# A change to a kernel

A Trainium2 kernel in raw Bass. Each change is traced through the code before it is run; then its result is given, and at the end why.

## The inputs

From the reference program:

~~~python
kernel_name = 'mk_sandwich_d2_jaxref_r8_893c63'
~~~

The reference program's inputs, by name, type and shape:

~~~text
L0_attn_x: float32 [4, 512, 256]
L0_attn_A_log: float32 [256, 16]
L0_attn_D: float32 [256]
L0_attn_W_xproj: float32 [96, 256]
L0_attn_W_dt: float32 [256, 64]
L0_attn_b_dt: float32 [256]
L0_ffn_gamma: float32 [256]
L0_ffn_beta: float32 [256]
L0_ffn_weight: float32 [256, 256]
L0_ffn_bias: float32 [256]
L0_ffn_alpha: float32 [256]
L1_attn_W_delta: float32 [256, 128]
L1_attn_W_dt: float32 [128, 256]
L1_attn_b_dt: float32 [256]
L1_attn_W_B: float32 [256, 16]
L1_attn_W_C: float32 [256, 16]
L1_attn_A_log: float32 [256, 16]
L1_attn_D: float32 [256]
L1_ffn_gate_w: float32 [16, 256]
L1_ffn_w1: float32 [16, 176, 256]
L1_ffn_w2: float32 [16, 256, 176]
L1_ffn_w3: float32 [16, 176, 256]
L1_ffn_sw1: float32 [352, 256]
L1_ffn_sw2: float32 [256, 352]
L1_ffn_sw3: float32 [352, 256]
~~~

## The kernel

This version passes the check below. Parts that the changes do not touch are left out, as marked.

~~~python
import concourse.bass as bass
from concourse import mybir
from contextlib import ExitStack
F32 = mybir.dt.float32
BF16 = mybir.dt.bfloat16
U32 = mybir.dt.uint32
ALU = mybir.AluOpType
ACT = mybir.ActivationFunctionType
AX = mybir.AxisListType
P = 128
D = 256
H = D // P
BATCH, SEQ = 4, 512
T = BATCH * SEQ
C = T // P
CQ = 4
Q = C // CQ
N = 16
RANK = (64, 128)
E = 16
ES = 18
INTER = 176
IR = INTER - P
EPS = 1e-5
UNITS = N * H
STEPS = BATCH * N
STATE_RING, ABAR_RING, CREP_RING, V_RING, B_RING = 8, 4, 4, 4, 4
TILES = 2 * T // P + E - 1
LOADS = 4
AHEAD = 2
SUM_LAG = 6
SHARED_FIRST = 10
ZERO_TILES = 2
def sandwich_kernel(nc, x, eye, a_log, d_skip, w_in, w_dt, b_dt, gamma, beta, weight, bias, alpha,
                    gate_wt, upper, counts, w13, w2, c_rows, x_sorted, y_sorted, out):
    ctx = ExitStack()
    with ctx:
        def sb(name, shape, dt=F32):
            return ctx.enter_context(nc.sbuf_tensor(name, shape, dt))
        def sem(name):
            return ctx.enter_context(nc.semaphore(name))
        X = sb("residual", [P, C, D])
        tok_a = sb("tok_a", [P, C, D])
        feat_a = sb("feat_a", [P, H, T])
        arena = sb("arena", [P, 3 * H * T // 1])
        dtT = arena[:, 0:H * T].rearrange("p (h t) -> p h t", h=H)
        uT = arena[:, H * T:2 * H * T].rearrange("p (h t) -> p h t", h=H)
        state = arena[:, 2 * H * T:2 * H * T + STATE_RING * SEQ].rearrange("p (r t) -> p r t", r=STATE_RING)
        w2a = arena[:, 0:ES * D].rearrange("p (e d) -> p e d", e=ES)
        w2b = arena[0:IR, ES * D:2 * ES * D].rearrange("p (e d) -> p e d", e=ES)
        yT = uT
        ring_end = 2 * CREP_RING * SEQ
        rings = sb("rings", [P, ring_end + 2 * T])
        crep = rings[:, 0:CREP_RING * SEQ].rearrange("p (r t) -> p r t", r=CREP_RING)
        abar = rings[:, CREP_RING * SEQ:(CREP_RING + ABAR_RING) * SEQ].rearrange("p (r t) -> p r t", r=ABAR_RING)
        bcT = rings[0:2 * N, ring_end:ring_end + T]
        v_ring = rings[:, ring_end:ring_end + V_RING * CQ * D].rearrange("p (r c d) -> p r c d", r=V_RING, c=CQ)
        dtpT = rings[:, ring_end + T:ring_end + 2 * T]
        f_moe = rings[:, 0:C * D].rearrange("p (c d) -> p c d", c=C)
        tile_x = rings[:, C * D:C * D + LOADS * D].rearrange("p (r d) -> p r d", r=LOADS)
        tile_y = rings[:, C * D + LOADS * D:C * D + 2 * LOADS * D].rearrange("p (r d) -> p r d", r=LOADS)
        tile_xT = rings[:, C * D + 2 * LOADS * D:C * D + (2 * LOADS + 2) * D]\
            .rearrange("p (r h t) -> p r h t", r=2, h=H)
        w13_sb = sb("w13_sb", [P, H, ES, 2 * INTER])
        ident = sb("ident", [P, P])
        b_tok = sb("b_tok", [P, C, N])
        ident_bf = sb("ident_bf", [P, P], BF16)
# ... lines 68 to 84 left out
        not_first = counts_sb[:, 2 * E + TILES:]
        route = arena[:, 2 * ES * D:]
        cut = [0]
        def part(*shape):
            size = 1
            for n in shape:
                size *= n
            view = route[:, cut[0]:cut[0] + size]
            cut[0] += size
            return view.rearrange("p (a b) -> p a b", a=shape[0])
# ... lines 95 to 106 left out
        y_k = [tok_a, w13_sb[:, 0].rearrange("p e i -> p (e i)")[:, 0:C * D].rearrange("p (c d) -> p c d", c=C)]
        st6 = sb("st6", [P, C, 6])
        mom = sb("mom", [P, C, 2])
        std = sb("std", [P, C])
        rstd, shift = sb("rstd", [P, C]), sb("shift", [P, C])
        eps_sb = sb("eps_sb", [P, 1])
        probs = sb("probs", [P, C, E])
        row = sb("row", [P, C])
        top8 = sb("top8", [P, C, 8])
        top8i = sb("top8i", [P, C, 8], U32)
        top2 = sb("top2", [P, C, 2])
        silu = sb("silu", [P, 2, INTER])
        gated = sb("gated", [P, 2, INTER])
        gatedT = sb("gatedT", [P, 2, 2, P])
        early = w13_sb[:, :, :, :].rearrange("p h e i -> p (h e i)")
        f_tok = [early[:, 0:C * D].rearrange("p (c d) -> p c d", c=C),
                 rings[:, ring_end:ring_end + C * D].rearrange("p (c d) -> p c d", c=C)]
        a_signT = early[:, C * D:3 * C * D // 2].bitcast(BF16).rearrange("p (h t) -> p h t", h=H)
        w_buf = early[:, 2 * C * D:3 * C * D].rearrange("p (h t) -> p h t", h=H)
        bank = [ctx.enter_context(nc.psum_tensor(f"bank{i}", [P, 512], F32)) for i in range(8)]
        ysum = bank[4:6]
        ysum_of = [bank[4:6], bank[6:8]]
        work = bank[6:8]
        logits = [b[:, 0:CQ * E].rearrange("p (c e) -> p c e", c=CQ) for b in bank[2:2 + Q]]
        ld_ident, ld_ffn, ld_gate, ld_w13, ld_w2, stored = (
            sem(n) for n in ("ld_ident", "ld_ffn", "ld_gate", "ld_w13", "ld_w2", "stored"))
        ld_x = [sem(f"ld_x{q}") for q in range(Q)]
        ld_ssm = [sem(f"ld_ssm{l}") for l in range(2)]
# ... lines 135 to 163 left out
        gate_ready, sm_in, sm_out = sem("gate_ready"), sem("sm_in"), sem("sm_out")
        up_ready, silu_ready, gated_ready, gT_ready, gT_copied, moe_ready, moe_copied = (
            sem(n) for n in ("up_ready", "silu_ready", "gated_ready", "gT_ready", "gT_copied", "moe_ready", "moe_copied"))
        onehot_ready, prefix_ready, slots_ready, experts_ready = (
            sem(n) for n in ("onehot_ready", "prefix_ready", "slots_ready", "experts_ready"))
        zeros_ready, sorted_zeroed, sorted_ready = sem("zeros_ready"), sem("sorted_zeroed"), sem("sorted_ready")
        x_loaded = [sem(f"x_loaded{k}") for k in range(LOADS)]
        y_stored = [sem(f"y_stored{k}") for k in range(LOADS)]
        xt_ready, xt_copied, tup_ready, tsilu_ready, tgated_ready, tgT_ready, tgT_copied, ty_ready, ty_copied = (
            sem(n) for n in ("xt_ready", "xt_copied", "tup_ready", "tsilu_ready", "tgated_ready", "tgT_ready",
                             "tgT_copied", "ty_ready", "ty_copied"))
        y_gathered = [sem(f"y_gathered{c}") for c in range(C)]
        out_ready = sem("out_ready")
        into_ssm = ["x_stat", "x_norm", "turn", "proj", "pre", "err"]
        softplus = ["log", "dt", "u_turn"]
        out_of_ssm = ["y_turn", "y_stat", "y_add"]
        ffn = ["f_stat", "g_stat", "f_norm", "f_turn", "f_mm", "f_back", "r_stat", "r_add"]
        routing = ["x_stat", "x_norm", "turn", "gate", "softmax", "pick"]
        combine = [("gates", 3), ("m_add", 0), ("gates", 5), ("m_add", 1), ("gates", C - SHARED_FIRST),
                   ("m_stat", 0), ("m_stat", 1), ("m_add", 2), ("m_norm", 0), ("m_stat", 2), ("m_norm", 1),
                   ("m_add", 3), ("m_out", 0), ("m_stat", 3), ("m_norm", 2), ("m_out", 1), ("m_norm", 3),
                   ("m_out", 2), ("m_out", 3)]
        def norm_of(name, l):
            return {"y_add": (f_tok[l - 1], f_tok[l - 1], y_normed), "f_norm": (tok_a, X, g_normed),
                    "r_add": (f_tok[0], f_tok[0], r_normed), "m_norm": (f_moe, f_moe, m_normed)}[name]
        block = ctx.enter_context(nc.Block())
        @block.sync
        def _(sp):
            for q in range(Q):
                g = slice(q * CQ, (q + 1) * CQ)
                sp.dma_start(X[:, g, :], x.rearrange("(c p) d -> p c d", p=P)[:, g, :]).then_inc(ld_x[q], 16)
                if q == 0:
                    sp.dma_start(ident[:, :], eye).then_inc(ld_ident, 16)
            for l in range(2):
                for dst, src in ((a_sb[l], a_log[l]), (dskip_sb[l], d_skip[l]), (bdt_sb[l], b_dt[l])):
                    view = src.rearrange("(h p) n -> p h n", p=P) if dst is a_sb[l] else src
                    sp.dma_start(dst[:], view).then_inc(ld_ssm[l], 16)
                sp.dma_start(win_sb[l][:, :, :], w_in[l].rearrange("(h p) r -> p h r", p=P)).then_inc(ld_ssm[l], 16)
                sp.dma_start(wdt_sb[l][:, :], w_dt[l]).then_inc(ld_ssm[l], 16)
            sp.dma_start(fw_sb[:, :, :], weight.rearrange("(h p) d -> p h d", p=P)).then_inc(ld_ffn, 16)
            for dst, src in ((gamma_sb, gamma), (beta_sb, beta), (bias_sb, bias), (alpha_sb, alpha)):
                sp.dma_start(dst[:, :], src).then_inc(ld_ffn, 16)
            sp.dma_start(gatew_sb[:, :, :], gate_wt.rearrange("(h p) e -> p h e", p=P)).then_inc(ld_gate, 16)
            sp.dma_start(upper_sb[:, :], upper).then_inc(ld_gate, 16)
            sp.dma_start(counts_sb[:, :], counts.partition_broadcast(P)).then_inc(ld_gate, 16)
            x_tiles = x_sorted.rearrange("(t p) d -> t p d", p=P)
            y_tiles = y_sorted.rearrange("(t p) d -> t p d", p=P)
            def store_c(l):
                for q in range(Q):
                    t = slice(q * SEQ, (q + 1) * SEQ)
                    sp.wait_ge(bc_copied, l * Q + q + 1)
                    sp.dma_start(c_rows[l][:, t], bcT[N:2 * N, t]).then_inc(c_stored[q], 16)
            def load_c(l, s):
                b, n = s // N, s % N
                if n == 0:
                    sp.wait_ge(c_stored[b], 16 * (l + 1))
                if s >= CREP_RING or l:
                    sp.wait_ge(hc_ready, l * BATCH * UNITS + H * (s + 1 - CREP_RING))
                sp.dma_start(crep[:, s % CREP_RING, :], c_rows[l][n, b * SEQ:(b + 1) * SEQ].partition_broadcast(P))\
                  .then_inc(crep_loaded[s % CREP_RING], 16)
            store_c(0)
            sp.wait_ge(zeros_ready, 1)
            for s in range(STEPS):
                load_c(0, s)
                lo, hi = s * TILES // STEPS, (s + 1) * TILES // STEPS
                if hi > lo:
                    sp.dma_start(x_tiles[lo:hi].rearrange("t p d -> (t p) d"), zeros[:, :]).then_inc(sorted_zeroed, 16)
            store_c(1)
            for s in range(STEPS):
                load_c(1, s)
                if s == 0:
                    sp.wait_ge(dt_ready, 2 * BATCH * H)
                if s % 2 == 0:
                    for e in range(s // 2 * ES // (STEPS // 2), (s // 2 + 1) * ES // (STEPS // 2)):
                        sp.dma_start(w13_sb[:, :, e, :], w13[e].rearrange("(h p) i -> p h i", p=P)).then_inc(ld_w13, 16)
            sp.wait_ge(ytr_copied, 2 * Q * H)
            sp.dma_start(w2a, w2[:, 0:P, :].rearrange("e p d -> p e d")).then_inc(ld_w2, 16)
            sp.dma_start(w2b, w2[:, P:INTER, :].rearrange("e p d -> p e d")).then_inc(ld_w2, 16)
            sp.wait_ge(sorted_ready, 16 * 2 * C)
            def tile_load(at, i):
                if i >= LOADS:
                    sp.wait_ge(xt_ready, at(i - LOADS + 1))
                sp.dma_start(tile_x[:, i % LOADS, :], x_tiles[at.slice(i)].rearrange("t p d -> (t p) d"))\
                  .then_inc(x_loaded[i % LOADS], 16)
            def tile_store(at, i):
                sp.wait_ge(ty_copied, at(i + 1))
                sp.dma_start(y_tiles[at.slice(i)].rearrange("t p d -> (t p) d"), tile_y[:, i % LOADS, :])\
                  .then_inc(y_stored[i % LOADS], 16)
            lead = LOADS + 3
            rounds = (TILES - lead) // LOADS
# ... lines 254 to 268 left out
        def _(dve):
# ... lines 270 to 272 left out
            def done(ins, times=1):
                steps[0] += times
                return ins.then_inc(dve_done, 1)
            def settle():
                dve.wait_ge(dve_done, steps[0])
            def stat(src, q, ready=None, count=0, each=1):
                for c in range(q * CQ, (q + 1) * CQ):
                    j = c - q * CQ
                    if ready is not None and j % each == 0:
                        dve.wait_ge(ready, count + j // each + 1)
                    done(dve.bn_stats(st6[:, c, :], src[:, c, :]))
                settle()
                for c in range(q * CQ, (q + 1) * CQ):
                    ins = dve.bn_aggr(mom[:, c, :], st6[:, c, :])
                ins.then_inc(var_ready, 1)
                norms[0] += 1
                stat_of[q] = norms[0]
# ... lines 290 to 302 left out
            def stage(name, q, l):
# ... lines 304 to 332 left out
                elif name == "dt":
# ... lines 334 to 337 left out
                    for h in range(H - 1):
                        dve.wait_ge(dt_ready, k * H + h + 1)
                        dve.tensor_tensor(uT[:, h, t], dtT[:, h, t], feat_a[:, h, t], ALU.mult).then_inc(u0_ready, 1)
                elif name == "y_stat":
                    stat(f_tok[l - 1], q, ytr_copied, ((l - 1) * Q + q) * 2, 2)
# ... lines 343 to 396 left out
            def ssm_weights(l):
                dve.wait_ge(ld_ssm[l], 80)
                dve.wait_ge(a_exp_ready, l + 1)
                dve.tensor_scalar(a_sb[l][:, :, :], a_sb[l][:, :, :], -1.0, None, ALU.mult).then_inc(a_ready, 1)
            def b_columns(l):
                dve.wait_ge(btok_ready, l + 1)
                dve.tensor_copy(b_tok[:, :, :], bank[0][:, :].rearrange("p (c k) -> p c k", c=C)[:, :, 0:N])\
                   .then_inc(btok_copied, 1)
            def input_part(l, s):
                b, n = s // N, s % N
                if s >= V_RING:
                    dve.wait_ge(b_ready, l * BATCH * UNITS + H * (s + 1 - V_RING))
                c = b * CQ + CQ - 1
                dve.tensor_scalar(v_ring[:, s % V_RING, CQ - 1, :], tok_a[:, c, :], b_tok[:, c, n:n + 1], None, ALU.mult)\
                   .then_inc(v_dve_ready, 1)
            def y_out(l, b):
                dve.wait_ge(state_free, l * BATCH * UNITS + (b + 1) * UNITS)
                for h in range(H):
                    t = slice(b * SEQ, (b + 1) * SEQ)
                    dve.scalar_tensor_tensor(yT[:, h, t], feat_a[:, h, t], dskip_sb[l][:, h:h + 1], ysum_of[b % 2][h][:, :],
                                             ALU.mult, ALU.add).then_inc(ysum_free, 1)
            def scan(l):
# ... lines 419 to 425 left out
                for s in range(STEPS):
                    for h in range(H):
# ... lines 428 to 432 left out
                        dve.tensor_tensor_scan(state[:, u % STATE_RING, :], abar[:, u % ABAR_RING, :], bank[u % B_RING][:, :],
                                               0.0, ALU.mult, ALU.add).then_inc(h_ready, 1)
                        if h == 0 and s % 2 == 0 and s + AHEAD < STEPS:
                            input_part(l, s + AHEAD)
                    if s >= N and s % N == 2:
                        y_out(l, s // N - 1)
                y_out(l, BATCH - 1)
# ... lines 440 to 444 left out
            dve.wait_ge(ld_ident, 16)
            dve.tensor_copy(ident_bf[:, :], ident[:, :]).then_inc(fsign_in, 1)
            ssm_weights(0)
            b_columns(0)
# ... lines 449 to 463 left out
            for name, q in in_turn(out_of_ssm + ffn + into_ssm):
                stage(name, q, 1)
            b_columns(1)
            for name, q in in_turn(softplus):
                stage(name, q, 1)
            scan(1)
            for name, q in in_turn(out_of_ssm + routing):
                stage(name, q, 2)
            shared_done = [0]
            def shared_gates(n):
                for i in range(shared_done[0], shared_done[0] + n):
                    dve.wait_ge(silu_ready, i + 1)
                    dve.tensor_tensor(gated[:, i % 2, :], silu[:, i % 2, :], bank[i % 2][:, INTER:2 * INTER],
                                      ALU.mult).then_inc(gated_ready, 1)
                shared_done[0] += n
            dve.wait_ge(prefix_ready, 1)
            done(dve.tensor_copy(chunk_count, work[1][:, 0:C * E].rearrange("p (c e) -> p e c", c=C)))
            settle()
            done(dve.tensor_tensor_scan(chunk_end.rearrange("p e c -> p (e c)"), not_first,
                                        chunk_count.rearrange("p e c -> p (e c)"), 0.0, ALU.mult, ALU.add))
            shared_gates(2)
            settle()
            done(dve.tensor_tensor(more_rows, chunk_end[:, :, C - 1:C].to_broadcast([P, E, E]),
                                   iota_rows.unsqueeze(1).to_broadcast([P, E, E]), ALU.is_gt))
            settle()
# ... lines 489 to 508 left out
            shared_gates(2)
            done(dve.tensor_tensor(past_end, tile_end[:, :].unsqueeze(1).to_broadcast([P, TILES, E]),
                                   iota_tile.unsqueeze(2).to_broadcast([P, TILES, E]), ALU.is_le))
            settle()
            done(dve.tensor_reduce(tile_ef[:, :], past_end, AX.X, ALU.add))
            settle()
            dve.tensor_scalar(tile_e[:, :], tile_ef[:, :], float(E - 1), None, ALU.min).then_inc(experts_ready, 1)
            def tile_in(at, i):
                dve.wait_ge(xt_ready, at(i + 1))
                dve.tensor_copy(tile_xT[:, i % 2].rearrange("p h t -> p (h t)"), work[i % 2][:, 0:D]).then_inc(xt_copied, 1)
            def tile_gate(at, i):
                dve.wait_ge(tsilu_ready, at(i + 1))
                dve.tensor_tensor(gated[:, i % 2, :], silu[:, i % 2, :], bank[i % 2][:, INTER:2 * INTER],
                                  ALU.mult).then_inc(tgated_ready, 1)
            def tile_out(at, i):
                if i >= LOADS:
                    dve.wait_ge(y_stored[i % LOADS], at.stored(i))
                dve.wait_ge(ty_ready, at(i + 1))
                dve.tensor_copy(tile_y[:, i % LOADS, :], ysum[i % 2][:, 0:D]).then_inc(ty_copied, 1)
            def tile_step(at, i):
                if i >= 0:
                    tile_gate(at, i)
                if i + 2 < TILES:
                    tile_in(at, i + 2)
                if i >= 1:
                    tile_out(at, i - 1)
            shared_gates(2 * SHARED_FIRST - shared_done[0])
            run_tiles(dve, tile_step)
            tile_out(Tile(), TILES - 1)
            for name, q in combine:
                if name == "gates":
                    shared_gates(2 * (SHARED_FIRST + q) - shared_done[0])
                elif name == "m_add":
                    dve.wait_ge(moe_copied, (q + 1) * CQ)
                    for j in range(CQ + 1):
                        for k, c in ((0, q * CQ + j), (1, q * CQ + j - 1)):
                            if not 0 <= c - q * CQ < CQ:
                                continue
                            if k == 0:
                                dve.wait_ge(y_gathered[c], 16 * 2)
                            else:
                                dve.wait_ge(dve_done, steps[0] - (j < CQ))
                            done(dve.scalar_tensor_tensor(f_moe[:, c, :], y_k[k][:, c, :], top8[:, c, k:k + 1],
                                                          f_moe[:, c, :], ALU.mult, ALU.add))
                    settle()
                elif name == "m_stat":
                    stat(f_moe, q)
                elif name == "m_norm":
                    scale(name, q)
                else:
                    for c in range(q * CQ, (q + 1) * CQ, 2):
                        dve.wait_ge(m_normed, c + 2)
                        dve.tensor_tensor(X[:, c:c + 2, :], X[:, c:c + 2, :], f_moe[:, c:c + 2, :], ALU.add).then_inc(out_ready, 1)
        @block.scalar
        def _(act):
            roots, norms = [0], [0]
            def root(q):
                g = slice(q * CQ, (q + 1) * CQ)
                roots[0] += 1
                act.wait_ge(var_ready, roots[0])
                act.activation(std[:, g], mom[:, g, 1], ACT.Sqrt, bias=eps_sb[:, 0:1]).then_inc(std_ready, 1)
            def normalise(name, q, l):
                norms[0] += 1
                act.wait_ge(scale_ready, norms[0])
                dst, src, signal = norm_of(name, l)
                for c in range(q * CQ, (q + 1) * CQ):
                    act.activation(dst[:, c, :], src[:, c, :], ACT.Identity, scale=rstd[:, c:c + 1], bias=shift[:, c:c + 1])\
                       .then_inc(signal, 1)
            def stage(name, q, l):
                g = slice(q * CQ, (q + 1) * CQ)
                t = slice(q * SEQ, (q + 1) * SEQ)
                k = l * Q + q
                if name in ("x_stat", "y_stat", "f_stat", "g_stat", "r_stat", "m_stat"):
                    root(q)
                elif name in ("y_add", "f_norm", "r_add", "m_norm"):
                    normalise(name, q, l)
                elif name == "turn":
                    for h in range(H):
                        act.wait_ge(tr_ready, k * H + h + 1)
                        act.activation(feat_a[:, h, t], work[h][:, :], ACT.Copy).then_inc(tr_copied, 1)
                elif name == "proj":
                    act.wait_ge(proj_ready, 2 * k + 1)
                    act.activation(dtpT[0:RANK[l], t], bank[0][0:RANK[l], :], ACT.Copy).then_inc(proj_copied, 1)
                    act.wait_ge(proj_ready, 2 * k + 2)
                    act.activation(bcT[:, t], bank[1][0:2 * N, :], ACT.Copy).then_inc(bc_copied, 1)
                elif name == "pre":
                    for h in range(H):
                        act.wait_ge(pre_ready, k * H + h + 1)
                        act.activation(dtT[:, h, t], bank[2 + h][:, :], ACT.Relu, bias=bdt_sb[l][:, h:h + 1])
                        act.activation(uT[:, h, t], bank[2 + h][:, :], ACT.Abs, bias=bdt_sb[l][:, h:h + 1])\
                           .then_inc(pre_used, 1)
                    for h in range(H):
                        act.wait_ge(pre_used, k * H + h + 1)
                        act.activation(uT[:, h, t], uT[:, h, t], ACT.Exp, scale=-1.0).then_inc(exp_ready, 1)
                elif name == "log":
                    for h in range(H):
                        act.wait_ge(err_ready, k * H + h + 1)
                        act.activation(w_buf[:, h, t], w_buf[:, h, t], ACT.Ln).then_inc(ln_ready, 1)
                elif name == "u_turn":
                    for j in range(2):
                        act.wait_ge(utr_ready, k * 2 + j + 1)
                        act.activation(tok_a[:, q * CQ + 2 * j:q * CQ + 2 * j + 2, :],
                                       bank[4 + j][:, :].rearrange("p (c d) -> p c d", c=2), ACT.Copy).then_inc(utr_copied, 1)
                elif name == "y_turn":
                    for j in range(2):
                        act.wait_ge(ytr_ready, ((l - 1) * Q + q) * 2 + j + 1)
                        act.activation(f_tok[l - 1][:, q * CQ + 2 * j:q * CQ + 2 * j + 2, :],
                                       bank[j][:, :].rearrange("p (c d) -> p c d", c=2), ACT.Copy).then_inc(ytr_copied, 1)
                elif name == "f_turn":
                    if q == 0:
                        act.wait_ge(fsign_in, 2)
                        act.activation(fw_sign[:, :, :], fw_sb[:, :, :], ACT.Sign).then_inc(fsign_out, 1)
                        act.wait_ge(fwT_ready, 1)
                        act.activation(fw_signT[:, :, :], bank[4][:, 0:D].bitcast(BF16).rearrange("p (h d) -> p h d", h=H),
                                       ACT.Copy).then_inc(fwT_copied, 1)
                        act.wait_ge(ld_ffn, 80)
                    for h in range(H):
                        act.wait_ge(ftr_ready, q * H + h + 1)
                        act.activation(a_signT[:, h, t], bank[2 + h][:, :], ACT.Sign, scale=gamma_sb[:, h:h + 1],
                                       bias=beta_sb[:, h:h + 1]).then_inc(ftr_copied, 1)
                elif name == "softmax":
                    act.wait_ge(sm_in, q + 1)
                    act.activation(probs[:, g, :], probs[:, g, :], ACT.Exp).then_inc(sm_out, 1)
                elif name == "f_back":
                    for j in range(2):
                        act.wait_ge(ftok_ready, q * 2 + j + 1)
                        act.activation(f_tok[0][:, q * CQ + 2 * j:q * CQ + 2 * j + 2, :],
                                       bank[j][:, :].rearrange("p (c d) -> p c d", c=2), ACT.Copy).then_inc(ftok_copied, 1)
            def scan(l):
                base = l * BATCH * UNITS
                def input_part(s):
                    b, n = s // N, s % N
                    if s >= V_RING:
                        act.wait_ge(b_ready, base + H * (s + 1 - V_RING))
                    for j in range(CQ - (s % 2 == 0)):
                        c = b * CQ + j
                        ins = act.activation(v_ring[:, s % V_RING, j, :], tok_a[:, c, :], ACT.Copy, scale=b_tok[:, c, n:n + 1])
                    ins.then_inc(v_ready, 1)
                def decay(s):
                    b, n = s // N, s % N
                    for h in range(H):
                        u = s * H + h
                        if u >= ABAR_RING:
                            act.wait_ge(h_ready, base + u + 1 - ABAR_RING)
                        act.activation(abar[:, u % ABAR_RING, :], dtT[:, h, b * SEQ:(b + 1) * SEQ], ACT.Exp,
                                       scale=a_sb[l][:, h, n:n + 1]).then_inc(abar_ready, 1)
# ... lines 655 to 668 left out
            for l in range(2):
                act.wait_ge(ld_ssm[l], 80)
                act.activation(a_sb[l][:, :, :], a_sb[l][:, :, :], ACT.Exp).then_inc(a_exp_ready, 1)
            for name, q in in_turn(softplus):
                stage(name, q, 0)
            scan(0)
            for name, q in [*in_turn(out_of_ssm + ffn + into_ssm), *in_turn(softplus)]:
                stage(name, q, 1)
            scan(1)
            for name, q in in_turn(out_of_ssm + routing):
                stage(name, q, 2)
            def shared(lo, hi):
                for i in range(2 * lo, 2 * hi + 2):
                    if i < 2 * hi:
                        act.wait_ge(up_ready, i + 1)
                        act.activation(silu[:, i % 2, :], bank[i % 2][:, 0:INTER], ACT.Silu).then_inc(silu_ready, 1)
                    if 2 * lo <= i - 1 < 2 * hi:
                        act.wait_ge(gT_ready, i)
                        turned_out((i - 1) % 2).then_inc(gT_copied, 1)
                    c = (i - 2) // 2
                    if i % 2 and c >= lo:
                        act.wait_ge(moe_ready, c + 1)
                        act.activation(f_moe[:, c, :], ysum[c % 2][:, 0:D], ACT.Copy).then_inc(moe_copied, 1)
            def turned_out(k):
                act.activation(gatedT[:, k, 0, :], bank[2 + k][:, 0:P], ACT.Copy)
                return act.activation(gatedT[0:IR, k, 1, :], bank[2 + k][0:IR, P:2 * P], ACT.Copy)
            def tile_step(at, i):
                if 0 <= i + 1 < TILES:
                    act.wait_ge(tup_ready, at(i + 2))
                    act.activation(silu[:, (i + 1) % 2, :], bank[(i + 1) % 2][:, 0:INTER], ACT.Silu).then_inc(tsilu_ready, 1)
                if i >= 0:
                    act.wait_ge(tgT_ready, at(i + 1))
                    turned_out(i % 2).then_inc(tgT_copied, 1)
            shared(0, SHARED_FIRST)
            run_tiles(act, tile_step)
            shared(SHARED_FIRST, C)
            for name, q in combine:
                stage(name, q, 2)
        @block.gpsimd
        def _(pool):
            def product(l):
                base = l * BATCH * UNITS
                for u in range(BATCH * UNITS):
                    k = u // H
                    if u % H == 0:
                        pool.wait_ge(crep_loaded[k % CREP_RING], 16 * (l * STEPS // CREP_RING + k // CREP_RING + 1))
                    pool.wait_ge(h_ready, base + u + 1)
                    s = state[:, u % STATE_RING, :]
                    pool.tensor_tensor(s, s, crep[:, k % CREP_RING, :], ALU.mult).then_inc(hc_ready, 1)
            def stage(name, q, l):
                g = slice(q * CQ, (q + 1) * CQ)
                if name in ("y_add", "r_add"):
                    f, f_normed, x_added = (f_tok[l - 1], y_normed, y_added) if name == "y_add" else (f_tok[0], r_normed, r_added)
                    for c in range(q * CQ, (q + 1) * CQ):
                        n = ((l - 1) * C if name == "y_add" else 0) + c + 1
                        pool.wait_ge(f_normed, n)
                        pool.tensor_tensor(X[:, c, :], X[:, c, :], f[:, c, :], ALU.add).then_inc(x_added, 1)
                elif name == "dt":
                    k = l * Q + q
                    t = slice(q * SEQ, (q + 1) * SEQ)
                    pool.wait_ge(dt_ready, (k + 1) * H)
                    pool.tensor_tensor(uT[:, H - 1, t], dtT[:, H - 1, t], feat_a[:, H - 1, t], ALU.mult).then_inc(u_ready, 1)
            for name, q in [*in_turn(into_ssm), *in_turn(softplus)]:
                stage(name, q, 0)
# ... lines 733 to 754 left out
        def _(pe):
            def stage(name, q, l):
# ... lines 757 to 784 left out
                elif name == "pre":
# ... lines 786 to 790 left out
                    for h in range(H):
                        pe.matmul(bank[2 + h][:, :], wdt_sb[l][:, h * P:(h + 1) * P], dtpT[0:RANK[l], t],
                                  start=True, stop=True).then_inc(pre_ready, 1)
                elif name == "gate":
                    if q == 0:
# ... lines 796 to 853 left out
                elif name == "f_back":
                    pe.wait_ge(scaled, (q + 1) * H)
                    pe.wait_ge(ytr_copied if q == 0 else ftok_copied, Q * 2 if q == 0 else q * 2)
                    for j in range(2):
                        for i in range(2):
# ... lines 859 to 863 left out
            def scan(l):
                base = l * BATCH * UNITS
                def inputs(u):
                    s, h = u // H, u % H
                    if h == 0:
                        pe.wait_ge(v_ready, l * STEPS + s + 1)
                        if s % 2 == 0:
                            pe.wait_ge(v_dve_ready, (l * STEPS + s) // 2 + 1)
                    if u >= B_RING:
                        pe.wait_ge(h_ready, base + u + 1 - B_RING)
                    for j in range(CQ):
                        ins = pe.transpose(bank[u % B_RING][:, j * P:(j + 1) * P], v_ring[:, s % V_RING, j, h * P:(h + 1) * P],
                                           ident[:, :])
                    ins.then_inc(b_ready, 1)
                def total(u):
                    b, n, h = u // UNITS, u % UNITS // H, u % H
                    if n == 0 and b >= 2:
                        pe.wait_ge(ysum_free, (l * BATCH + b - 2) * H + h + 1)
                    pe.wait_ge(hc_ready, base + u + 1)
                    pe.matmul(ysum_of[b % 2][h][:, :], ident[:, :], state[:, u % STATE_RING, :], start=n == 0,
                              stop=n == N - 1).then_inc(state_free, 1)
                pe.wait_ge(pre_used, (l + 1) * BATCH * H)
# ... lines 886 to 892 left out
            def b_columns(l):
                pe.wait_ge(bc_copied, (l + 1) * Q)
                for c in range(C):
                    ins = pe.transpose(bank[0][:, c * 2 * N:(c + 1) * 2 * N], bcT[:, c * P:(c + 1) * P], ident[0:2 * N, 0:2 * N])
                ins.then_inc(btok_ready, 1)
            pe.wait_ge(ld_ident, 16)
# ... lines 899 to 910 left out
            for name, q in in_turn(out_of_ssm + routing):
                stage(name, q, 2)
            def up(xT, e, k):
                for h in range(H):
                    ins = pe.matmul(bank[k][:, 0:2 * INTER], xT[h], w13_sb[:, h, e, :], start=h == 0, stop=h == H - 1)
                return ins
            def turn(k):
                pe.transpose(bank[2 + k][:, 0:P], gated[:, k, 0:P], ident[:, :])
                return pe.transpose(bank[2 + k][0:IR, P:2 * P], gated[:, k, P:INTER], ident[:, :])
            def down(o, e, k, first, last):
                pe.matmul(ysum[o][:, 0:D], gatedT[:, k, 0, :], w2a[:, e, :], start=first, stop=False)
                return pe.matmul(ysum[o][:, 0:D], gatedT[0:IR, k, 1, :], w2b[:, e, :], start=False, stop=last)
            def expert_rows():
                pe.wait_ge(onehot_ready, Q)
                flat = picked.rearrange("p c e -> p (c e)")
                pe.matmul(work[0][:, 0:C * E], upper_sb[:, :], flat, start=True, stop=True)
                pe.matmul(work[1][:, 0:C * E], ones[:, :], flat, start=True, stop=True).then_inc(prefix_ready, 1)
            def shared(lo, hi):
                for i in range(2 * lo, 2 * hi + 2):
                    if i < 2 * hi:
                        if i >= 2:
                            pe.wait_ge(gated_ready, i - 1)
                        c = i // 2
                        up([feat_a[:, h, c * P:(c + 1) * P] for h in range(H)], E + i % 2, i % 2).then_inc(up_ready, 1)
                    if i == 1:
                        expert_rows()
                    if 2 * lo <= i - 1 < 2 * hi:
                        pe.wait_ge(gated_ready, i)
                        turn((i - 1) % 2).then_inc(gT_ready, 1)
                    if i - 2 >= 2 * lo:
                        j = i - 2
                        c = j // 2
                        pe.wait_ge(gT_copied, j + 1)
                        if j % 2 == 0 and c >= 2:
                            pe.wait_ge(moe_copied, c - 1)
                        ins = down(c % 2, E + j % 2, j % 2, j % 2 == 0, j % 2 == 1)
                        if j % 2:
                            ins.then_inc(moe_ready, 1)
            expert_reg = [pe.alloc_register(f"expert{k}") for k in range(LOADS)]
            def expert(i):
                return pe.snap(expert_reg[i % LOADS], min_val=0, max_val=E - 1)
            def tile_step(at, i):
                if 0 <= i + 1 < TILES:
                    pe.reg_load(expert_reg[(i + 1) % LOADS], tile_e[0:1, at.slice(i + 1)])
                if i + 2 < TILES:
                    j = i + 2
                    pe.wait_ge(x_loaded[j % LOADS], at.loaded(j))
                    for h in range(H):
                        if h and i >= 3:
                            pe.wait_ge(ty_copied, at(i - 2))
                        ins = pe.transpose(work[j % 2][:, h * P:(h + 1) * P], tile_x[:, j % LOADS, h * P:(h + 1) * P], ident[:, :])
                    ins.then_inc(xt_ready, 1)
                if 0 <= i + 1 < TILES:
                    pe.wait_ge(xt_copied, at(i + 2))
                    up([tile_xT[:, (i + 1) % 2, h, :] for h in range(H)], bass.ds(expert(i + 1), 1), (i + 1) % 2).then_inc(tup_ready, 1)
                if i >= 0:
                    pe.wait_ge(tgated_ready, at(i + 1))
                    turn(i % 2).then_inc(tgT_ready, 1)
                if i >= 1:
                    tile_down(at, i - 1)
            def tile_down(at, i):
                if i >= TILES - 3:
                    pe.wait_ge(ty_copied, i - 1)
                pe.wait_ge(tgT_copied, at(i + 1))
                down(i % 2, bass.ds(expert(i), 1), i % 2, True, True).then_inc(ty_ready, 1)
            pe.wait_ge(ld_w13, 16 * ES)
            pe.wait_ge(ld_w2, 32)
            shared(0, SHARED_FIRST)
            pe.wait_ge(moe_copied, SHARED_FIRST)
            pe.wait_ge(experts_ready, 1)
            run_tiles(pe, tile_step)
            tile_down(Tile(), TILES - 1)
            pe.wait_ge(ty_copied, TILES)
            shared(SHARED_FIRST, C)
def in_turn(stages):
    for step in range(len(stages) + Q - 1):
        for q in reversed(range(Q)):
            if 0 <= step - q < len(stages):
                yield stages[step - q], q
class Tile:
    def __init__(self, m=None):
        self.m = m
    def __call__(self, i):
        return i if self.m is None else self.m * LOADS + i
    def loaded(self, i):
        n = 16 * (i // LOADS + 1)
        return n if self.m is None else self.m * 16 + n
    def stored(self, i):
        n = 16 * (i // LOADS)
        return n if self.m is None else self.m * 16 + n
    def slice(self, i):
        return slice(i, i + 1) if self.m is None else bass.ds(self.m * LOADS + i, 1)
def run_tiles(engine, step):
    first = LOADS + 2
    rounds = (TILES - 2 - first) // LOADS
    for i in range(-2, first):
        step(Tile(), i)
    with engine.Fori(0, rounds) as m:
        for k in range(LOADS):
            step(Tile(m), first + k)
    for i in range(first + rounds * LOADS, TILES):
        step(Tile(), i)
def kernel(**inputs):
    import numpy as np
    import concourse.bacc as bacc
    from concourse import mybir as mb
    from concourse.bass_utils import run_bass_kernel_spmd as launch
    i = {k: np.asarray(v) for k, v in inputs.items()}
    sw1, sw3 = (i[f"L1_ffn_{n}"].reshape(ES - E, INTER, D) for n in ("sw1", "sw3"))
    sw2 = i["L1_ffn_sw2"].reshape(D, ES - E, INTER).transpose(1, 0, 2)
    w1, w3, w2 = (np.concatenate([i[f"L1_ffn_{n}"], s]) for n, s in (("w1", sw1), ("w3", sw3), ("w2", sw2)))
    arrays = {
        "x": i["L0_attn_x"].reshape(T, D),
        "eye": np.eye(P, dtype=np.float32),
        "a_log0": i["L0_attn_A_log"], "a_log1": i["L1_attn_A_log"],
        "d_skip0": i["L0_attn_D"].reshape(H, P).T, "d_skip1": i["L1_attn_D"].reshape(H, P).T,
        "w_in0": i["L0_attn_W_xproj"].T,
        "w_in1": np.concatenate([i["L1_attn_W_delta"], i["L1_attn_W_B"], i["L1_attn_W_C"]], axis=1),
        "w_dt0": i["L0_attn_W_dt"].T, "w_dt1": i["L1_attn_W_dt"],
        "b_dt0": i["L0_attn_b_dt"].reshape(H, P).T, "b_dt1": i["L1_attn_b_dt"].reshape(H, P).T,
        "weight": i["L0_ffn_weight"],
        **{n: i[f"L0_ffn_{n}"].reshape(H, P).T for n in ("gamma", "beta", "bias", "alpha")},
        "gate_wt": i["L1_ffn_gate_w"].T, "upper": np.triu(np.ones((P, P), np.float32), 1),
        "counts": np.concatenate([np.arange(E), P * np.arange(E), np.arange(TILES),
                                  np.arange(E * C) % C != 0]).astype(np.float32),
        "w13": np.concatenate([w1, w3], axis=1).transpose(0, 2, 1), "w2": w2.transpose(0, 2, 1),
    }
    arrays = {k: np.ascontiguousarray(v) for k, v in arrays.items()}
    nc = bacc.Bacc("TRN2", target_bir_lowering=False, num_devices=1)
    ap = {k: nc.dram_tensor(k, v.shape, mb.dt.from_np(v.dtype), kind="ExternalInput").ap() for k, v in arrays.items()}
    for k in ("a_log", "d_skip", "w_in", "w_dt", "b_dt"):
        ap[k] = [ap.pop(f"{k}{l}") for l in range(2)]
    ap["out"] = nc.dram_tensor("out", (T, D), F32, kind="ExternalOutput").ap()
    ap["c_rows"] = [nc.dram_tensor(f"c_rows{l}", (N, T), F32, kind="Internal").ap() for l in range(2)]
    for k in ("x_sorted", "y_sorted"):
        ap[k] = nc.dram_tensor(k, (TILES * P, D), F32, kind="Internal").ap()
    sandwich_kernel(nc, **ap)
    r = launch(nc, [arrays], core_ids=[0])
    return r.results[0]["out"].reshape(BATCH, SEQ, D)
~~~

## The check

Each version is built for the chip and then run in the instruction-level simulator with its race detector on. The run must end, and the outputs must be finite and agree with the reference within bounds. A version can fail by a data race, a semaphore race, a deadlock, NaN or inf, wrong values, a read of memory that it has not written, or a refusal by the build. The simulator fills memory that was never written with NaN and refuses most reads of bytes that still belong to an earlier tile.

## Change 1, to the kernel above

~~~diff
--- before.py
+++ after.py
@@ -21,6 +21,7 @@
 ES = 18
 INTER = 176
 IR = INTER - P
+SR = 2 * INTER - 2 * P
 EPS = 1e-5
 UNITS = N * H
 STEPS = BATCH * N
@@ -29,10 +30,10 @@
 LOADS = 4
 AHEAD = 2
 SUM_LAG = 6
-SHARED_FIRST = 10
+SHARED_FIRST = 13
 ZERO_TILES = 2
 def sandwich_kernel(nc, x, eye, a_log, d_skip, w_in, w_dt, b_dt, gamma, beta, weight, bias, alpha,
-                    gate_wt, upper, counts, w13, w2, c_rows, x_sorted, y_sorted, out):
+                    gate_wt, upper, counts, w13, w2, w2s, c_rows, x_sorted, y_sorted, out):
     ctx = ExitStack()
     with ctx:
         def sb(name, shape, dt=F32):
@@ -48,6 +49,7 @@
         state = arena[:, 2 * H * T:2 * H * T + STATE_RING * SEQ].rearrange("p (r t) -> p r t", r=STATE_RING)
         w2a = arena[:, 0:ES * D].rearrange("p (e d) -> p e d", e=ES)
         w2b = arena[0:IR, ES * D:2 * ES * D].rearrange("p (e d) -> p e d", e=ES)
+        w2_last = arena[0:SR, (ES + E) * D:(ES + E + 1) * D]
         yT = uT
         ring_end = 2 * CREP_RING * SEQ
         rings = sb("rings", [P, ring_end + 2 * T])
@@ -116,8 +118,8 @@
         top8i = sb("top8i", [P, C, 8], U32)
         top2 = sb("top2", [P, C, 2])
         silu = sb("silu", [P, 2, INTER])
-        gated = sb("gated", [P, 2, INTER])
-        gatedT = sb("gatedT", [P, 2, 2, P])
+        gated = sb("gated", [P, 2, 2 * INTER])
+        gatedT = sb("gatedT", [P, 2, 3, P])
         early = w13_sb[:, :, :, :].rearrange("p h e i -> p (h e i)")
         f_tok = [early[:, 0:C * D].rearrange("p (c d) -> p c d", c=C),
                  rings[:, ring_end:ring_end + C * D].rearrange("p (c d) -> p c d", c=C)]
@@ -237,8 +239,10 @@
                     for e in range(s // 2 * ES // (STEPS // 2), (s // 2 + 1) * ES // (STEPS // 2)):
                         sp.dma_start(w13_sb[:, :, e, :], w13[e].rearrange("(h p) i -> p h i", p=P)).then_inc(ld_w13, 16)
             sp.wait_ge(ytr_copied, 2 * Q * H)
-            sp.dma_start(w2a, w2[:, 0:P, :].rearrange("e p d -> p e d")).then_inc(ld_w2, 16)
-            sp.dma_start(w2b, w2[:, P:INTER, :].rearrange("e p d -> p e d")).then_inc(ld_w2, 16)
+            sp.dma_start(w2a[:, E:ES, :], w2s[0:2 * P, :].rearrange("(k p) d -> p k d", p=P)).then_inc(ld_w2, 16)
+            sp.dma_start(w2_last, w2s[2 * P:2 * INTER, :]).then_inc(ld_w2, 16)
+            sp.dma_start(w2a[:, 0:E, :], w2[:, 0:P, :].rearrange("e p d -> p e d")).then_inc(ld_w2, 16)
+            sp.dma_start(w2b[:, 0:E, :], w2[:, P:INTER, :].rearrange("e p d -> p e d")).then_inc(ld_w2, 16)
             sp.wait_ge(sorted_ready, 16 * 2 * C)
             def tile_load(at, i):
                 if i >= LOADS:
@@ -473,7 +477,8 @@
             def shared_gates(n):
                 for i in range(shared_done[0], shared_done[0] + n):
                     dve.wait_ge(silu_ready, i + 1)
-                    dve.tensor_tensor(gated[:, i % 2, :], silu[:, i % 2, :], bank[i % 2][:, INTER:2 * INTER],
+                    c, g = i // 2, i % 2
+                    dve.tensor_tensor(gated[:, c % 2, g * INTER:(g + 1) * INTER], silu[:, g, :], bank[g][:, INTER:2 * INTER],
                                       ALU.mult).then_inc(gated_ready, 1)
                 shared_done[0] += n
             dve.wait_ge(prefix_ready, 1)
@@ -518,7 +523,7 @@
                 dve.tensor_copy(tile_xT[:, i % 2].rearrange("p h t -> p (h t)"), work[i % 2][:, 0:D]).then_inc(xt_copied, 1)
             def tile_gate(at, i):
                 dve.wait_ge(tsilu_ready, at(i + 1))
-                dve.tensor_tensor(gated[:, i % 2, :], silu[:, i % 2, :], bank[i % 2][:, INTER:2 * INTER],
+                dve.tensor_tensor(gated[:, i % 2, 0:INTER], silu[:, i % 2, :], bank[i % 2][:, INTER:2 * INTER],
                                   ALU.mult).then_inc(tgated_ready, 1)
             def tile_out(at, i):
                 if i >= LOADS:
@@ -678,17 +683,19 @@
             for name, q in in_turn(out_of_ssm + routing):
                 stage(name, q, 2)
             def shared(lo, hi):
-                for i in range(2 * lo, 2 * hi + 2):
-                    if i < 2 * hi:
-                        act.wait_ge(up_ready, i + 1)
-                        act.activation(silu[:, i % 2, :], bank[i % 2][:, 0:INTER], ACT.Silu).then_inc(silu_ready, 1)
-                    if 2 * lo <= i - 1 < 2 * hi:
-                        act.wait_ge(gT_ready, i)
-                        turned_out((i - 1) % 2).then_inc(gT_copied, 1)
-                    c = (i - 2) // 2
-                    if i % 2 and c >= lo:
-                        act.wait_ge(moe_ready, c + 1)
-                        act.activation(f_moe[:, c, :], ysum[c % 2][:, 0:D], ACT.Copy).then_inc(moe_copied, 1)
+                for c in range(lo, hi + 2):
+                    if c < hi:
+                        for g in range(2):
+                            act.wait_ge(up_ready, 2 * c + g + 1)
+                            act.activation(silu[:, g, :], bank[g][:, 0:INTER], ACT.Silu).then_inc(silu_ready, 1)
+                    if lo <= c - 1 < hi:
+                        k = (c - 1) % 2
+                        act.wait_ge(gT_ready, c)
+                        act.activation(gatedT[:, k, 0:2, :], bank[2 + k][:, 0:2 * P].rearrange("p (a b) -> p a b", a=2), ACT.Copy)
+                        act.activation(gatedT[0:SR, k, 2, :], bank[2 + k][0:SR, 2 * P:3 * P], ACT.Copy).then_inc(gT_copied, 1)
+                    if c - 2 >= lo:
+                        act.wait_ge(moe_ready, c - 1)
+                        act.activation(f_moe[:, c - 2, :], ysum[c % 2][:, 0:D], ACT.Copy).then_inc(moe_copied, 1)
             def turned_out(k):
                 act.activation(gatedT[:, k, 0, :], bank[2 + k][:, 0:P], ACT.Copy)
                 return act.activation(gatedT[0:IR, k, 1, :], bank[2 + k][0:IR, P:2 * P], ACT.Copy)
@@ -926,26 +933,29 @@
                 pe.matmul(work[0][:, 0:C * E], upper_sb[:, :], flat, start=True, stop=True)
                 pe.matmul(work[1][:, 0:C * E], ones[:, :], flat, start=True, stop=True).then_inc(prefix_ready, 1)
             def shared(lo, hi):
-                for i in range(2 * lo, 2 * hi + 2):
-                    if i < 2 * hi:
-                        if i >= 2:
-                            pe.wait_ge(gated_ready, i - 1)
-                        c = i // 2
-                        up([feat_a[:, h, c * P:(c + 1) * P] for h in range(H)], E + i % 2, i % 2).then_inc(up_ready, 1)
-                    if i == 1:
+                for c in range(lo, hi + 2):
+                    if c < hi:
+                        for g in range(2):
+                            if c:
+                                pe.wait_ge(gated_ready, 2 * c - 1 + g)
+                            up([feat_a[:, h, c * P:(c + 1) * P] for h in range(H)], E + g, g).then_inc(up_ready, 1)
+                    if c == 0:
                         expert_rows()
-                    if 2 * lo <= i - 1 < 2 * hi:
-                        pe.wait_ge(gated_ready, i)
-                        turn((i - 1) % 2).then_inc(gT_ready, 1)
-                    if i - 2 >= 2 * lo:
-                        j = i - 2
-                        c = j // 2
-                        pe.wait_ge(gT_copied, j + 1)
-                        if j % 2 == 0 and c >= 2:
-                            pe.wait_ge(moe_copied, c - 1)
-                        ins = down(c % 2, E + j % 2, j % 2, j % 2 == 0, j % 2 == 1)
-                        if j % 2:
-                            ins.then_inc(moe_ready, 1)
+                    if lo <= c - 1 < hi:
+                        k = (c - 1) % 2
+                        pe.wait_ge(gated_ready, 2 * c)
+                        for a in range(3):
+                            m = P if a < 2 else SR
+                            ins = pe.transpose(bank[2 + k][0:m, a * P:(a + 1) * P], gated[:, k, a * P:a * P + m], ident[:, :])
+                        ins.then_inc(gT_ready, 1)
+                    if c - 2 >= lo:
+                        k = c % 2
+                        pe.wait_ge(gT_copied, c - 1)
+                        if c >= 4:
+                            pe.wait_ge(moe_copied, c - 3)
+                        pe.matmul(ysum[k][:, 0:D], gatedT[:, k, 0, :], w2a[:, E, :], start=True, stop=False)
+                        pe.matmul(ysum[k][:, 0:D], gatedT[:, k, 1, :], w2a[:, E + 1, :], start=False, stop=False)
+                        pe.matmul(ysum[k][:, 0:D], gatedT[0:SR, k, 2, :], w2_last, start=False, stop=True).then_inc(moe_ready, 1)
             expert_reg = [pe.alloc_register(f"expert{k}") for k in range(LOADS)]
             def expert(i):
                 return pe.snap(expert_reg[i % LOADS], min_val=0, max_val=E - 1)
@@ -974,7 +984,7 @@
                 pe.wait_ge(tgT_copied, at(i + 1))
                 down(i % 2, bass.ds(expert(i), 1), i % 2, True, True).then_inc(ty_ready, 1)
             pe.wait_ge(ld_w13, 16 * ES)
-            pe.wait_ge(ld_w2, 32)
+            pe.wait_ge(ld_w2, 64)
             shared(0, SHARED_FIRST)
             pe.wait_ge(moe_copied, SHARED_FIRST)
             pe.wait_ge(experts_ready, 1)
@@ -1017,8 +1027,7 @@
     from concourse.bass_utils import run_bass_kernel_spmd as launch
     i = {k: np.asarray(v) for k, v in inputs.items()}
     sw1, sw3 = (i[f"L1_ffn_{n}"].reshape(ES - E, INTER, D) for n in ("sw1", "sw3"))
-    sw2 = i["L1_ffn_sw2"].reshape(D, ES - E, INTER).transpose(1, 0, 2)
-    w1, w3, w2 = (np.concatenate([i[f"L1_ffn_{n}"], s]) for n, s in (("w1", sw1), ("w3", sw3), ("w2", sw2)))
+    w1, w3 = (np.concatenate([i[f"L1_ffn_{n}"], s]) for n, s in (("w1", sw1), ("w3", sw3)))
     arrays = {
         "x": i["L0_attn_x"].reshape(T, D),
         "eye": np.eye(P, dtype=np.float32),
@@ -1033,7 +1042,8 @@
         "gate_wt": i["L1_ffn_gate_w"].T, "upper": np.triu(np.ones((P, P), np.float32), 1),
         "counts": np.concatenate([np.arange(E), P * np.arange(E), np.arange(TILES),
                                   np.arange(E * C) % C != 0]).astype(np.float32),
-        "w13": np.concatenate([w1, w3], axis=1).transpose(0, 2, 1), "w2": w2.transpose(0, 2, 1),
+        "w13": np.concatenate([w1, w3], axis=1).transpose(0, 2, 1), "w2": i["L1_ffn_w2"].transpose(0, 2, 1),
+        "w2s": i["L1_ffn_sw2"].T,
     }
     arrays = {k: np.ascontiguousarray(v) for k, v in arrays.items()}
     nc = bacc.Bacc("TRN2", target_bir_lowering=False, num_devices=1)
~~~

### Trace

1. The hunks, in order.
 - Constants: `SR` = 2·176 − 2·128 = 96; `SHARED_FIRST` 10 → 13; new argument `w2s`.
 - `w2_last`: a view on arena partitions 0–95, columns 34·256 to 35·256.
 - `gated` becomes [P, 2, 352] and `gatedT` [P, 2, 3, 128].
 - SP: four w2 DMAs instead of two, each adding 16 to `ld_w2`.
 - DVE: `shared_gates` writes `gated[:, c % 2, g*INTER:...]`; `tile_gate` writes `gated[..., 0:INTER]`.
 - ACT and PE: `shared` goes per chunk, with banks 0–1 (up), 2–3 (turn), 4–5 (`ysum`), and semaphores `up_ready`, `silu_ready`, `gated_ready`, `gT_ready`, `gT_copied`, `moe_ready`, `moe_copied`.
 - PE: `ld_w2` wait 32 → 64.
 - Host: `w2` holds 16 experts; `w2s` is `sw2.T`.

2. Weights. `sw2` was reshaped (D, 2, 176), so it is [256, 352], and `w2s` is [352, 256]. Rows 0–255 land in `w2a[:, 16:18, :]` as k·128 + p; rows 256–351, 96 of them, land in `w2_last`. Does `w2_last` overlap `w2b[:, 0:E, :]`? `w2b` starts at column 18·256, and expert 15 ends at 34·256, where `w2_last` begins. Its end, 35·256, lies below `route` at 36·256. `pe.wait_ge(ld_w2, 64)` is the full total of four DMAs, so all have landed before any `down` or shared matmul. All four destinations are written after the same `ytr_copied` wait as before. Closed.

3. Shapes. The three transposes read `gated` columns 0–127, 128–255 and 256–351. Outputs are 128, 128 and 96 partitions, in bank columns 0–383, inside the 512 fp32 that the Trainium skill's PSUM page gives one bank. ACT copies columns 0–255 as two blocks of 128 on both sides, and 96 rows of the third. The last matmul uses 96 rows on both operands. All 352 products are written by two gates before the turn's `gated_ready` ≥ 2c. The three-matmul chain has `start` only on its first member, and the group's output is the same [128, 256] throughout.

4. First trips of `shared(0, 13)`. c = 0: two ups raise `up_ready` to 2, then `expert_rows`. ACT makes silu 1 and 2; DVE, after `prefix_ready`, reaches `shared_gates(2)` and raises `gated_ready` to 2. c = 1: PE waits 1, then 2, for the two ups, then 2 for the turn of chunk 0. c = 2: PE waits 3 and 4, turns chunk 1, then waits `gT_copied` ≥ 1 for chunk 0's down. DVE supplies the next gates with its second `shared_gates(2)` and then the remainder; the left-out DVE lines between may hold more calls, but `2 * SHARED_FIRST - shared_done[0]` tops up to 26 in any case. No circular wait appears.

5. Are buffers reused too soon? Chunk c's up into bank g waits `gated_ready` 2c−1+g, which is exactly the gate of chunk c−1, group g; that gate follows ACT's silu of the same bank. The same wait protects `silu[:, g]`. For `gated[c % 2]`, gate c follows up c, which PE issues after turn c−2, and the Trainium skill's TensorE page states that matmuls start and complete in program order. So the old slot has been read.

6. For bank 2+k, turn c−1 follows, by the previous trip's `gT_copied` wait, the copy of chunk c−3. For `gatedT[k]`, ACT's write for c−1 waits `gT_ready` c, issued after chunk c−3's matmuls. For `ysum`, chunk 4−2 = 2 at c = 4 waits `moe_copied` ≥ 1, meaning chunk 0 has been copied. The increment sits on the second of two `gatedT` copies on ACT's queue, which the PSUM page calls strict FIFO. These close.

7. Phase borders. The last trip of the first part, c = 14, downs chunk 12, waiting `gT_copied` 13 and `moe_copied` 11. Then `pe.wait_ge(moe_copied, SHARED_FIRST)` = 13 holds the tiles. `tile_gate` and `down` keep to the first 176 columns and blocks 0–1. `shared(13, 16)` opens after `ty_copied` ≥ 47, with `gated_ready` waits 25 and 26, already met, since DVE reached 26 before the tiles. Trip 14 waits 27 and 28, trip 15 waits 29 and 30, the turn at trip 16 waits 32. `silu_ready` ends at 2·16 = 32; ACT makes no more in `shared`, because `if c < hi` stops at 16.

8. Does every other user of `SHARED_FIRST` agree with 13? The list reads `combine = [("gates", 3), ("m_add", 0), ("gates", 5), ("m_add", 1), ("gates", C - SHARED_FIRST), ...`. Only the third entry follows the constant; the numbers 3 and 5 are unchanged by the diff. The user is `shared_gates(2 * (SHARED_FIRST + q) - shared_done[0])`.
 - Before: 10+3 = 13 → 26 gates, 10+5 = 15 → 30, 10+6 = 16 → 32. Right.
 - After, `("gates", 3)`: 2·16 − 26 = 6 gates, i = 26 to 31. `shared_done` is 32, everything there is.
 - `("m_add", 0)`: needs `moe_copied` ≥ 4, met.
 - `("gates", 5)`: 2·18 − 32 = 4 more, i = 32 to 35.

9. What does i = 32 do? `dve.wait_ge(silu_ready, i + 1)` asks for 33. The printed `silu_ready` increments are the ones in ACT's `shared`: 26 in the first part, 6 in the second, 32 in all. Tiles raise `tsilu_ready`, a different semaphore. No 33rd arrives, so DVE stops there for ever. The operands for chunk 16 use c % 2 = 0 and g = 0, in range, so the instruction itself builds.

10. Could ACT break it? After `shared(13, 16)`, ACT runs `combine` and reaches `("m_stat", 0)`, where `root` waits `var_ready`, which comes from DVE's `stat`. DVE's `m_stat` lies behind the stuck gate. So ACT waits too, and no `out_ready` increment of the `m_out` stages is ever issued. The kernel does not end, on any schedule.

11. Remaining places. `y_k[1]` covers the first 4096 columns of `w13_sb[:, 0]`; shared experts start at 16·352 = 5632, so the later second shared part still reads intact weights there. SBUF growth is 352·4 + 256·4 = 2432 bytes per partition; the whole total cannot be formed, as several allocations are left out.

12. Weighing. The rewritten pipeline, the weight layout and the reuse of banks all close. The certain fault is the stale `("gates", 5)`: DVE asks for a 33rd silu where 32 exist. It is met on every schedule, before any output is complete, and no race or bad read was found ahead of it. The forecast is a hang.

Verdict before the run: it deadlocks (chance of passing: 3 in 100).

### Result

The version deadlocked.

~~~text
DeadlockException: Deadlock detected!
simulate(): machine quiescent with 21 timeline(s) still parked — deadlock:
  core 0 I-2772: parked on SemWait { wait: SyncWait { sync_type: semaphore, id: 175, ant_name: Some("silu_ready"), wait_mode: sem_ge_imm, wait_value: Some(33), wait_reg: None }, receive_overhead_ns: 7 }
  core 0 I-4679: parked on SemWait { wait: SyncWait { sync_type: semaphore, id: 113, ant_name: Some("var_ready"), wait_mode: sem_ge_imm, wait_value: Some(33), wait_reg: None }, receive_overhead_ns: 8 }
[cut]
~~~

## Trying a fix

Steps 8 to 10 found this fault. I-2772, parked on `silu_ready` at 33, is DVE's gate i = 32 from the stale `("gates", 5)`; ACT raises only 32. I-4679, parked on `var_ready` at 33, fits the `root` of `("m_stat", 0)`. The other parked timelines are cut.

~~~diff
--- before.py
+++ after.py
@@ -182,5 +182,5 @@
         ffn = ["f_stat", "g_stat", "f_norm", "f_turn", "f_mm", "f_back", "r_stat", "r_add"]
         routing = ["x_stat", "x_norm", "turn", "gate", "softmax", "pick"]
-        combine = [("gates", 3), ("m_add", 0), ("gates", 5), ("m_add", 1), ("gates", C - SHARED_FIRST),
+        combine = [("gates", 1), ("m_add", 0), ("gates", 2), ("m_add", 1), ("gates", C - SHARED_FIRST),
                    ("m_stat", 0), ("m_stat", 1), ("m_add", 2), ("m_norm", 0), ("m_stat", 2), ("m_norm", 1),
                    ("m_add", 3), ("m_out", 0), ("m_stat", 3), ("m_norm", 2), ("m_out", 1), ("m_norm", 3),
~~~

The targets become 2·14 = 28, 2·15 = 30 and 2·16 = 32, so DVE makes two gates in each of three entries and never asks for a 33rd silu. `m_add` 0 and 1 need `moe_copied` 4 and 8, both met by the first 13 chunks; the later adds follow all gates. No buffer grows. What remains is a fault in the final stages that the hang hid, or one resting on left-out lines; neither seems likely. Chance of passing: 92 in 100.

The patched version passed the check.

The pass confirms that gate targets of 28, 30 and 32 end the wait that nothing could meet, and that no second fault lay behind it in the simulator; the patched version was not run on a chip. The patch cures the fault and gives up no part of the change. The literals 1 and 2 are still fixed numbers: with `SHARED_FIRST` above 14 the second target, `SHARED_FIRST` + 2, would pass `C` = 16 and bring the same hang back, so they have to be checked again when that constant moves.

## Why change 1 failed

A wait for a count above the total of its increments never ends; the rule comes from the code's own counts. Before the change 10 + 3, 10 + 5 and 10 + 6 ended at chunk 16, exactly `C`, so no gate asked for more than ACT supplies. A chip would hang too: the Trainium skill's page on debugging hangs names unsatisfiable semaphore waits as a cause (not run).

The trace in hindsight. The forecast was right. Steps 8 and 9 decided it, and the first printed wait carries the value that they derived. Step 10's prediction that ACT would park on `var_ready` is borne out by the second. The pass of the patched version supports steps 2 to 7 and 11 in the simulator only, since it keeps the rewritten pipeline. Step 4 left the DVE lines between the calls open, and its top-up to 26 did not need them. No second fault was named, and none showed.

To carry over. When a constant that splits a fixed number of work items between two phases is changed, recompute every literal added to it, and check that the largest wait on each semaphore stays within the total its producer issues.
